# A change to a kernel

A Trainium2 kernel in raw Bass. Each change is traced through the code before it is run; then its result is given, and at the end why.

## The inputs

The reference program's inputs, by name, type and shape:

~~~text
x: float32 [32, 128, 256]
ctx_1024: float32 [32, 128, 256]
L0_ffn_Wr: float32 [256, 8]
L0_ffn_rb: float32 [8]
L0_ffn_W1: float32 [8, 256, 512]
L0_ffn_W2: float32 [8, 512, 256]
L0_ffn_W3: float32 [8, 256, 512]
L0_ffn_Ws1: float32 [256, 512]
L0_ffn_Ws2: float32 [512, 256]
L0_ffn_Ws3: float32 [256, 512]
L1_xattn_w_cq: float32 [256]
L1_xattn_b_cq: float32 []
L1_xattn_w_c: float32 [256]
L1_xattn_b_c: float32 []
L1_xattn_w_q: float32 [256]
L1_xattn_b_q: float32 []
L1_xattn_W_l: float32 [256, 1024]
L1_xattn_b_l: float32 [256]
L1_ffn_W_exp: float32 [256, 1024]
L1_ffn_b_exp: float32 [1024]
L1_ffn_up_weights: float32 [10, 512, 2, 2]
L1_ffn_up_bias: float32 [1024]
L1_ffn_down_weights: float32 [10, 512, 2, 2]
L1_ffn_W_con: float32 [1024, 256]
L1_ffn_b_con: float32 [256]
L1_ffn_down_bias: float32 [256]
~~~

## The kernel

This version passes the check below. Parts that the changes do not touch are left out, as marked.

~~~python
import concourse.bass as bass
from concourse import mybir
from contextlib import ExitStack
F32 = mybir.dt.float32
F16 = mybir.dt.float16
I32 = mybir.dt.int32
ALU = mybir.AluOpType
ACT = mybir.ActivationFunctionType
AX = mybir.AxisListType
MASK_AT, GATE_AT, ROUTED_AT = 16, 22, 48
P = 128
D = 256
C = D // P
EPS = 1e-5
HI, LO = 0, 1
PARTS = ((HI, HI), (HI, LO), (LO, HI))
PS = 4096.0
XS = 64.0
WS = 256.0
ES = 4.0
GS = 16.0
def due(count):
    return not isinstance(count, int) or count > 0
def steps(eng, first, last, lo, hi, unroll, body):
    assert lo % unroll == 0 and hi % unroll == 0
    for t in range(first, lo):
        body(t, t % unroll)
    if hi > lo:
        with eng.Fori(lo // unroll, hi // unroll) as i:
            for u in range(unroll):
                body(i * unroll + u, u)
    for t in range(hi, last):
        body(t, t % unroll)
def stage_on(n):
    return lambda t: not isinstance(t, int) or 0 <= t < n
def upto(t, n):
    return min(t, n) if isinstance(t, int) else t
def build_program(nc, x, ctx_in, Wr, rb, W1, W2, W3, Ws1, Ws2, Ws3, w_cq, b_cq, w_c, b_c, w_q, b_q,
                  WlT, b_l, WexpT, b_exp, up_w, up_bias, dn_w, W_con, b_con, dn_bias, out):
    NB = x.shape[0]
    E = W1.shape[0]
    H = W1.shape[2]
    HC = H // P
    HS = Ws1.shape[1]
    HSC = HS // P
    NH = 16
    DH = D // NH
# ... lines 48 to 53 stand in the diff
    sem = lambda name: ctx.enter_context(nc.semaphore(name))
    sems = lambda name, n: [sem(f"{name}{i}") for i in range(n)]
    per = lambda name, shape, dt=F32: ctx.enter_context(nc.sbuf_tensor(name, shape, dt))
    def dram(name, shape):
        return nc.dram_tensor(name, shape, F32, kind="Internal").ap()
    x1_d = dram("x1_d", (NB, P, D))
    h1_d = dram("h1_d", (NB, P, D))
# ... lines 61 to 67 stand in the diff
        mhalf = per("mhalf", [P, 1])
        epsc = per("epsc", [P, 1])
        spare = per("spare", [1, 3, 32])
        ones = per("ones", [P, P])
        logits = per("logits", [P, NB, E])
        gate = per("gate", [P, TOPK, NB])
        slot = per("slot", [P, TOPK, NB], I32)
        tile_expert = per("tile_expert", [1, NT], I32)
        wm = per("wm", [P, 3, E, 2, C * H], F16)
        shared = ctx.enter_context(ExitStack())
        per = lambda name, shape, dt=F32, scope=shared: scope.enter_context(nc.sbuf_tensor(name, shape, dt))
        stage = per("stage", [P, 3, C * H])
        wsm = per("wsm", [P, 3, 2, C * H], F16)
        turn = [0]
        def take_wait(eng):
            turn[0] = (turn[0] + 1) % 32
            if eng is nc.vector:
                eng.memset(spare[:, 0, turn[0]:turn[0] + 1], 0.0)
            elif eng is nc.scalar:
                eng.copy(spare[:, 2, turn[0]:turn[0] + 1], ones[0:1, 0:1])
            else:
                eng.tensor_tensor(out=spare[:, 1, turn[0]:turn[0] + 1], in0=ones[0:1, 0:1], in1=ones[0:1, 0:1], op=ALU.mult)
        s_ws = sem("s_ws")
        s_wsh = sem("s_wsh")
        s_c = sem("s_c")
        s_zero = sem("s_zero")
        with ExitStack() as ph:
            sb = lambda name, shape, dt=F32: ph.enter_context(nc.sbuf_tensor(name, shape, dt))
# ... lines 96 to 102 left out
            pT = sb("pT", [P, C, 2, HH, P], F16)
            va = sb("va", [P, 2, 2, NH, DH + 1], F16)
# ... lines 105 to 115 left out
            wr = sb("wr", [P, C, E])
# ... lines 117 to 122 left out
            s_wr = sem("s_wr")
            s_k0 = sem("s_k0")
            s_ld = sems("s_ld", 4)
            s_mv1, s_rs1, s_xn = (sem(n) for n in ("s_mv1", "s_rs1", "s_xn"))
            s_mv2, s_rs2, s_h1 = (sem(n) for n in ("s_mv2", "s_rs2", "s_h1"))
            s_tr1, s_ev1, s_bd, s_va = (sem(n) for n in ("s_tr1", "s_ev1", "s_bd", "s_va"))
            s_sc, s_mx, s_exp = (sem(n) for n in ("s_sc", "s_mx", "s_exp"))
            s_pt, s_pth, s_ptl, s_pv = (sem(n) for n in ("s_pt", "s_pth", "s_ptl", "s_pv"))
            s_rc, s_nm, s_x1 = (sem(n) for n in ("s_rc", "s_nm", "s_x1"))
            s_h1t, s_h1e, s_lg, s_lc = (sem(n) for n in ("s_h1t", "s_h1e", "s_lg", "s_lc"))
# ... lines 133 to 135 left out
            with nc.Block() as block:
                @block.sync
                def _(sp):
# ... lines 139 to 154 left out
                    def body(t, k):
                        load(t + 4, k)
                        fill(t, k)
                        if on(t):
                            sp.wait_ge(s_x1, t + 1)
                            sp.dma_start(x1_d[t, :, :], x1[:, k % 2, :]).then_inc(s_x1st[k % 2], 16)
                        if on(t - 1):
                            j = (k - 1) % 2
                            sp.wait_ge(s_h1, t)
                            sp.dma_start(h1_d[t - 1, :, :], h1[:, j, :]).then_inc(s_h1st[j], 16)
                            sp.wait_ge(s_h1e, t)
                            sp.dma_start(h1T_d[t - 1, :, :], h1T[:, j, :, :]).then_inc(s_h1Tst[j], 16)
# ... lines 167 to 171 left out
                    for j in range(2):
                        sp.wait_ge(s_x1st[j], 16 * (NB // 2))
                        sp.wait_ge(s_h1st[j], 16 * (NB // 2))
                        sp.wait_ge(s_h1Tst[j], 16 * (NB // 2))
                @block.gpsimd
                def _(pool):
                    nc.gpsimd.memset(ident[:, :], 1.0).then_inc(s_k0, 1)
# ... lines 179 to 183 left out
                    nc.gpsimd.memset(va[:, :, HI, :, DH:DH + 1], 1.0).then_inc(s_c, 1)
                    nc.gpsimd.memset(va[:, :, LO, :, DH:DH + 1], 0.0).then_inc(s_c, 1)
# ... lines 186 to 200 left out
                    def body(t, k):
# ... lines 202 to 214 left out
                        if on(t + 1):
# ... lines 216 to 224 left out
                            nc.gpsimd.tensor_tensor(out=va[:, a % 2, LO, :, 0:DH], in0=ctx_h,
                                                    in1=va[:, a % 2, HI, :, 0:DH], op=ALU.subtract).then_inc(s_va, 1)
                    steps(pool, *RANGE, body)
                @block.vector
                def _(dve):
# ... lines 230 to 239 left out
                    def weights_rest(t, h):
                        if on(t):
                            dve.wait_ge(s_pth, 2 * t + h + 1)
                            nc.vector.scalar_tensor_tensor(pT[:, h, LO, :, :], PT[:, :, :], PS, pT[:, h, HI, :, :],
                                                           ALU.mult, ALU.subtract).then_inc(s_ptl, 1)
                    def body(t, k):
# ... lines 246 to 251 left out
                        if on(t - 1):
# ... lines 253 to 258 left out
                            nc.vector.tensor_scalar(h1[:, a % 2, :], x1[:, a % 2, :], mv2[:, a, 0:1], rs2[:, a, 1:2],
                                                    ALU.subtract, ALU.mult).then_inc(s_h1, 1)
# ... lines 261 to 267 left out
                        if on(t - 1):
                            dve.wait_ge(s_lg, t)
                            nc.vector.tensor_scalar(logits[:, bass.ds(t - 1, 1), :].rearrange("p o e -> p (o e)"),
                                                    M[:, 0:E], 1.0 / 16.0, None, ALU.mult).then_inc(s_lc, 1)
                        if on(t + 3):
# ... lines 273 to 276 left out
                            nc.vector.tensor_scalar(xn[:, a % 2, :], xb[:, a, :], mv1[:, a, 0:1], rs1[:, a, 1:2],
                                                    ALU.subtract, ALU.mult).then_inc(s_xn, 1)
# ... lines 279 to 294 left out
                def _(act):
                    def body(t, k):
                        def weights_hi(h):
                            if on(t):
# ... lines 299 to 301 left out
                                nc.scalar.mul(pT[:, h, HI, :, :], PT[:, :, :], PS).then_inc(s_pth, 1)
# ... lines 303 to 331 left out
                        if isinstance(t, int) and 0 <= t - (NB - 4) < 3:
                            i = t - (NB - 4)
                            act.wait_ge(s_ws, 48)
                            nc.scalar.mul(wsm[:, i, HI, :], stage[:, i, :], WS).then_inc(s_wsh, 1)
                    steps(act, *RANGE, body)
                @block.tensor
                def _(pe):
# ... lines 339 to 368 left out
                    def body(t, k):
# ... lines 370 to 384 left out
                        if on(t - 1):
                            a = (k - 1) % 2
                            pe.wait_ge(s_h1, t)
                            pe.wait_ge(s_ev1, upto(t + 3, NB))
# ... lines 389 to 404 left out
        with ExitStack() as ph:
# ... lines 406 to 429 left out
            s_rb, s_i, s_v, s_e, s_mm = (sem(n) for n in ("s_rb", "s_i", "s_v", "s_e", "s_mm"))
# ... lines 431 to 443 left out
            s_up, s_sl, s_ml, s_dn, s_ad, s_ix = (sem(n) for n in ("s_up", "s_sl", "s_ml", "s_dn", "s_ad", "s_ix"))
            s_xh3, s_xl3, s_fh, s_fl, s_wh, s_wl = (sem(n) for n in ("s_xh3", "s_xl3", "s_fh", "s_fl", "s_wh", "s_wl"))
# ... lines 446 to 454 left out
            with nc.Block() as block:
                @block.sync
                def _(sp):
                    sp.dma_start(rbb[:, :], rb.rearrange("(o e) -> o e", o=1).broadcast_to([P, E])).then_inc(s_rb, 16)
                    def body(t, k):
                        if onp(t + 1):
                            for n2, kind, e in matrices(t + 1, (k + 1) % 4):
# ... lines 462 to 464 left out
                                sp.dma_start(stage[:, kind, :].rearrange("p (c n) -> p c n", n=w.shape[2]),
                                             w[one(e), :, :].rearrange("o k n -> (o k) n").rearrange(
                                                 "(c p) n -> p c n", p=P)).then_inc(s_st[kind], 16)
# ... lines 468 to 517 left out
                    def body(t, k):
                        up(t, k, 0)
                        down(t - 1, k + 1, 0)
                        up(t, k, 1)
                        down(t - 1, k + 1, 1)
                        if isinstance(t, int) and t == 0:
                            pe.wait_ge(s_i, 5)
                            pe.wait_ge(s_v, MASK_AT)
                            nc.tensor.matmul(R[:, 0, :, :], upper[:, :], mask[:, :, :], start=True, stop=True)
                            nc.tensor.matmul(R[:, 1, :, :], ones[:, :], mask[:, :, :], start=True,
                                             stop=True).then_inc(s_mm, 1)
                    steps(pe, 0, *RANGE3[1:], body)
                @block.scalar
                def _(act):
                    def body(t, k):
# ... lines 533 to 535 left out
                        if onp(t + 1):
# ... lines 537 to 540 left out
                            nc.scalar.mul(hp[:, a % 2, HI, :, :, :], hs[:, a, :, :, :], XS).then_inc(s_xh3, 1)
                        if onp(t - 1):
                            for n2, kind, e in matrices(t - 1, (k - 1) % 4):
                                act.wait_ge(s_st[kind], loads(t - 1, (k - 1) % 4))
                                take_wait(nc.scalar)
                                nc.scalar.mul(wm[:, kind, one(e), HI, :].rearrange("p o n -> p (o n)"),
                                              stage[:, kind, :], WS).then_inc(s_wh, 2)
                        if onp(t):
                            for h in range(2):
# ... lines 550 to 552 left out
                                nc.scalar.activation(sg[:, h, :, :], G[h][:, :, :], ACT.Silu,
                                                     scale=1 / (XS * WS)).then_inc(s_sl, 1)
# ... lines 555 to 557 left out
                                nc.scalar.copy(hh[:, k % 2, HI, 2 * h:2 * h + 2, :], hf[:, h, :, :]).then_inc(s_fh, 1)
                    steps(act, -4, *RANGE3[1:], body)
                @block.vector
                def _(dve):
# ... lines 562 to 566 left out
                    TT, TS, RED = nc.vector.tensor_tensor, nc.vector.tensor_scalar, nc.vector.tensor_reduce
# ... lines 568 to 624 left out
                    def mul(t, k, h):
                        if onp(t):
                            dve.wait_ge(s_sl, 2 * t + h + 1)
                            if due(2 * t - 1 + h):
                                dve.wait_ge(s_fh, 2 * t - 1 + h)
                            nc.vector.scalar_tensor_tensor(hf[:, h, :, :], U[h][:, :, :], ES / (XS * WS),
                                                           sg[:, h, :, :], ALU.mult, ALU.mult).then_inc(s_ml, 1)
                    def rest(t, k, h):
                        if onp(t):
                            dve.wait_ge(s_fh, 2 * t + h + 1)
                            nc.vector.tensor_tensor(hh[:, k % 2, LO, 2 * h:2 * h + 2, :], hf[:, h, :, :],
                                                    hh[:, k % 2, HI, 2 * h:2 * h + 2, :], ALU.subtract).then_inc(s_fl, 1)
# ... lines 637 to 643 left out
                    def body(t, k):
                        if onp(t + 1):
                            a = (k + 1) % 4
                            dve.wait_ge(s_xh3, t + 2)
                            nc.vector.scalar_tensor_tensor(hp[:, a % 2, LO, :, :, :], hs[:, a, :, :, :], XS,
                                                           hp[:, a % 2, HI, :, :, :], ALU.mult,
                                                           ALU.subtract).then_inc(s_xl3, 1)
                        if onp(t - 1):
                            for n2, kind, e in matrices(t - 1, (k - 1) % 4):
                                dve.wait_ge(s_wh, n2 + 2)
                                nc.vector.scalar_tensor_tensor(
                                    wm[:, kind, one(e), LO, :].rearrange("p o n -> p (o n)"), stage[:, kind, :], WS,
                                    wm[:, kind, one(e), HI, :].rearrange("p o n -> p (o n)"), ALU.mult,
                                    ALU.subtract).then_inc(s_wl, 2)
                        mul(t, k, 0)
                        rest(t, k, 0)
                        add(t - 1, (k - 1) % 4, 0)
                        mul(t, k, 1)
                        rest(t, k, 1)
                        add(t - 1, (k - 1) % 4, 1)
                        if isinstance(t, int) and t == -1:
                            choose()
                        if isinstance(t, int) and t == 0:
                            place()
                    steps(dve, -4, *RANGE3[1:], body)
                @block.gpsimd
                def _(pool):
                    nc.gpsimd.iota(revi[:, :], pattern=[[-1, E]], base=E, channel_multiplier=0,
                                   allow_small_or_imprecise_dtypes=True).then_inc(s_i, 1)
                    nc.gpsimd.iota(tid[:, :], pattern=[[1, NT]], base=0, channel_multiplier=0,
# ... lines 674 to 679 left out
                    pool.wait_ge(s_zero, 16 * (NT // 2))
                    pool.wait_ge(s_v, ROUTED_AT)
                    def rows(t, k):
                        if onp(t):
# ... lines 684 to 686 left out
                            nc.gpsimd.tensor_copy(ix[:, k, :, :], slot[:, :, bass.ds(t * 2, 2)]).then_inc(s_ix, 1)
                    def body(t, k):
                        rows(t + 1, (k + 1) % 4)
                        if onp(t):
                            pool.wait_ge(s_ix, t + 1)
                            pool.wait_ge(s_ht[k], (t - k) * 4 + 16)
                            take_wait(nc.gpsimd)
                            for i in range(2):
                                for j in range(TOPK):
                                    nc.gpsimd.indirect_dma_start(
                                        out=xs_d[:, :],
                                        out_offset=bass.IndirectOffsetOnAxis(ap=ix[:, k, j, i:i + 1], axis=0),
                                        in_=ht[:, k, i, :], in_offset=None).then_inc(s_scat[k], 16)
                    steps(pool, -1, NP, 4, NP - 4, 4, body)
                    for k in range(4):
                        pool.wait_ge(s_scat[k], 64 * (NP // 4))
        shared.close()
        per = lambda name, shape, dt=F32: ctx.enter_context(nc.sbuf_tensor(name, shape, dt))
        wut = per("wut", [P, FC, D + 1])
        wdn = per("wdn", [P, FC, D])
        bup = per("bup", [P, FC])
        wl = per("wl", [P, 4 * C, D])
        wmax = per("wmax", [P, 4])
        wexp = per("wexp", [P, 3, 2], I32)
        wscale = per("wscale", [P, 2, 2], I32)
        wdesc = per("wdesc", [P, 2])
        with ExitStack() as ph:
# ... lines 714 to 722 stand in the diff
            by = sb("by", [P, 2, F // 2])
            bdiag = sb("bdiag", [P, 2, F])
# ... lines 725 to 893 stand in the diff
                    pool.dma_start(wut[:, :, 0:D], WexpT.rearrange("(c p) d -> p c d", p=P)).then_inc(s_bl, 16)
                    pool.dma_start(wut[:, :, D], cols(b_exp), allow_slow_non_contiguous=True).then_inc(s_bl, 16)
                    pool.dma_start(ub[:, :], cols(up_bias), allow_slow_non_contiguous=True).then_inc(s_bl, 16)
                    pool.dma_start(wdn[:, :, :], W_con.rearrange("(c p) d -> p c d", p=P)).then_inc(s_bl, 16)
                    pool.dma_start(wl[:, :, :], WlT.rearrange("(c p) d -> p c d", p=P)).then_inc(s_bl, 16)
                    NS = P.bit_length() - 1
                    for j, w in enumerate((up_w, dn_w)):
                        for i in range(3):
                            pool.dma_start(big[:, j, i, :, :], w[NS + i].rearrange("(q p) i j -> p q (i j)", p=P),
                                           allow_slow_non_contiguous=True).then_inc(s_bl, 16)
                    plan = [(up_w, s, 0) for s in range(NS)] + [(dn_w, s, 1) for s in reversed(range(NS))]
                    count = [0]
                    TT = nc.gpsimd.tensor_tensor
# ... lines 907 to 911 left out
                    def link(ins):
                        count[0] += 1
                        ins.then_inc(s_bo, 1)
                        pool.wait_ge(s_bo, count[0])
                    def rotate(a, b, w, flip, t):
                        aa, ab, ba, bb = (0, 2, 1, 3) if flip else (0, 1, 2, 3)
                        TT(out=t[0], in0=w(aa), in1=a, op=ALU.mult).then_inc(s_bo, 1)
                        TT(out=t[1], in0=w(ab), in1=b, op=ALU.mult).then_inc(s_bo, 1)
                        TT(out=t[2], in0=w(ba), in1=a, op=ALU.mult).then_inc(s_bo, 1)
                        count[0] += 3
                        link(TT(out=t[3], in0=w(bb), in1=b, op=ALU.mult))
                        TT(out=a, in0=t[0], in1=t[1], op=ALU.add).then_inc(s_bo, 1)
                        count[0] += 1
                        link(TT(out=b, in0=t[2], in1=t[3], op=ALU.add))
                    def between_blocks(mat, width, j, i):
                        st = 2 ** i
                        for q in range(FC // 2):
                            a = q // st * 2 * st + q % st
                            rotate(mat[:, a, :], mat[:, a + st, :],
                                   lambda f: big[:, j, i, q, f:f + 1].broadcast_to([P, width]), j == 1,
                                   [bt4[:, x, 0:width] for x in range(4)])
# ... lines 933 to 935 left out
                    for j in range(2):
                        link(TT(out=bdiag[:, j, :].rearrange("p (b n) -> p b n", n=P),
                                in0=ident[:, :].unsqueeze(1).broadcast_to([P, FC, P]),
                                in1=ones[:, :].unsqueeze(1).broadcast_to([P, FC, P]), op=ALU.mult))
                    for n, (w, s, j) in enumerate(plan):
                        st = 2 ** s
                        pool.wait_ge(s_bw[n % 2], 16 * (n // 2 + 1))
                        v = bdiag[:, j, :].rearrange("p (k i s) -> p k i s", i=2, s=st)
                        c = bw[:, n % 2, :, :].rearrange("p (k s) f -> p k s f", s=st)
                        rotate(v[:, :, 0, :], v[:, :, 1, :], lambda f: c[:, :, :, f], j == 1,
                               [x[:, y, :].rearrange("p (k s) -> p k s", s=st) for x in (bt, by) for y in range(2)])
                        if n + 2 < len(plan):
                            load(n + 2)
# ... lines 949 to 961 stand in the diff
            sb = lambda name, shape, dt=F32: ph.enter_context(nc.sbuf_tensor(name, shape, dt))
            ps_ = lambda name, shape: ph.enter_context(nc.psum_tensor(name, shape, F32))
            ax = sb("ax", [P, 3, 2, D])
            cx = sb("cx", [P, 3, 2, D])
            yg = sb("yg", [P, 2, 2, TOPK, D])
            x2 = sb("x2", [P, 2, 2, D])
            st5 = sb("st5", [P, 2, 2, 6])
            mv5 = sb("mv5", [P, 2, 2, 2])
            rs5 = sb("rs5", [P, 2, 2, 2])
            sh5 = sb("sh5", [P, 2, 2])
# ... lines 972 to 1001 left out
            s_w5, s_b5 = sem("s_w5"), sem("s_b5")
            s_ax, s_cx, s_yg, s_x3st = sems("s_ax", 3), sems("s_cx", 3), sems("s_yg", 2), sems("s_x3st", 2)
            s_y1, s_x2, s_st5, s_mv5, s_ve5, s_rs5, s_sh5, s_c5, s_tp5 = (
                sem(f"s5_{n}") for n in ("y1", "x2", "st", "mv", "ve", "rs", "sh", "c5", "tp"))
            s_cw, s_qT, s_cT, s_S, s_nm, s_m5, s_pa, s_pr, s_pn, s_A, s_aT, s_U, s_uT, s_vT = (
                sem(f"s5_{n}") for n in ("cw", "qT", "cT", "S", "nm", "m5", "pa", "pr", "pn", "A", "aT", "U", "uT", "vT"))
            s_M, s_gm, s_be, s_br, s_qs, s_qn, s_wz, s_Z, s_xb, s_x3 = (
                sem(f"s5_{n}") for n in ("M", "gm", "be", "br", "qs", "qn", "wz", "Z", "xb", "x3"))
            wup, wdp = wm[:, 0, 0:C, :, :], wm[:, 1, 0:2, :, :]
            s_wt6, s_we6 = sem("s_wt6"), sem("s_we6")
# ... lines 1012 to 1017 left out
            with nc.Block() as block:
# ... lines 1019 to 1086 left out
                def _(dve):
                    TT, TS, STT = nc.vector.tensor_tensor, nc.vector.tensor_scalar, nc.vector.scalar_tensor_tensor
# ... lines 1089 to 1103 left out
                    for i in range(FC):
                        c, n = i * 2 // FC, i * 2 % FC * P
                        dve.wait_ge(s_whi, BASE_H + i + 1)
                        STT(wup[:, c, LO, n:n + 2 * P], Z5[i % 2][:, 0, :], wscale[:, 0, 0:1].bitcast(F32),
                            wup[:, c, HI, n:n + 2 * P], ALU.mult, ALU.subtract).then_inc(s_we6, 1)
# ... lines 1109 to 1139 left out
                    def row_max(p):
                        if 0 <= p < NP:
                            dve.wait_ge(s_S, p + 1)
                            RED(nm5[:, p % 2, :], S5[:, :, :], AX.X, ALU.max, negate=True).then_inc(s_nm, 1)
# ... lines 1144 to 1182 left out
                    def global_max(p):
                        if 0 <= p < NP:
# ... lines 1185 to 1187 left out
                            RED(gm5[:, p % 2, :], M5[:, :, :], AX.X, ALU.max, negate=True).then_inc(s_gm, 1)
# ... lines 1189 to 1205 left out
                    for i in range(2):
                        dve.wait_ge(s_whi, BASE_H + FC + i + 1)
                        STT(wdp[:, i, LO, :], half(wdn, i), wscale[:, 0, 1:2].bitcast(F32), wdp[:, i, HI, :],
                            ALU.mult, ALU.subtract).then_inc(s_we6, 1)
                @block.scalar
                def _(act):
# ... lines 1212 to 1236 left out
                    def scaled(p):
                        if 0 <= p < NP:
# ... lines 1239 to 1245 left out
                            nc.scalar.copy(qT[:, p % 2, :, :, :], Tq[:, :, :, :]).then_inc(s_qT, 1)
                    def plain(p):
                        if 0 <= p < NP:
# ... lines 1249 to 1251 left out
                            nc.scalar.copy(cT[:, p % 3, :, :, :], Tc[:, :, :, :]).then_inc(s_cT, 1)
                    def attention(p):
                        if 0 <= p < NP:
# ... lines 1255 to 1257 left out
                            nc.scalar.copy(aT[:, p % 2, :, :], A5[:, :, :]).then_inc(s_aT, 1)
                    def attended(p):
                        if 0 <= p < NP:
# ... lines 1261 to 1264 left out
                            nc.scalar.copy(uT[:, p % 2, :, :, :], U5[:, :, :, :]).then_inc(s_uT, 1)
# ... lines 1266 to 1282 left out
                    for i in range(2):
                        nc.scalar.mul(wdp[:, i, HI, :], half(wdn, i), wscale[:, 0, 1:2].bitcast(F32)).then_inc(s_whi, 1)
# ... lines 1285 to 1349 left out
                    def transpose_rows(p):
                        if 0 <= p < NP:
                            pe.wait_ge(s_c5, 2 * p + 2)
                            pe.wait_ge(s_cx[p % 3], 16 * (p // 3 + 1))
                            if p >= 1:
                                pe.wait_ge(s_cT, p)
                                pe.wait_ge(s_qT, p)
                            for j in range(2):
                                for c in range(C):
                                    nc.tensor.transpose(Tc[:, c, j, :], c5[:, p % 2, j, c * P:(c + 1) * P], ident[:, :])
                            for j in range(2):
                                for c in range(C):
                                    last = nc.tensor.transpose(Tq[:, c, j, :], cx[:, p % 3, j, c * P:(c + 1) * P], ident[:, :])
                            last.then_inc(s_tp5, 1)
# ... lines 1364 to 1383 left out
        with ExitStack() as ph:
# ... lines 1385 to 1398 left out
            s_b6 = sem("s_b6")
            s_w6, BASE_W = s_ws, 48
            s_l6, BASE_L = s_ld, 32 * (NB // 4)
            s_mv6, s_rs6, s_n6, s_t6, s_e6, s_h6, s_g6, s_y6, s_a6, s_o6 = (
                sem(f"s6_{i}") for i in range(10))
# ... lines 1404 to 1407 left out
            with nc.Block() as block:
# ... lines 1409 to 1411 left out
                    def body(t, k):
                        if onp(t + 4):
                            if due(2 * t + 2):
                                sp.wait_ge(s_o6, 2 * t + 2)
                            sp.dma_start(x6[:, k, :, :], x3_d[bass.ds((t + 4) * 2, 2), :, :].rearrange("t p n -> p t n")
                                         ).then_inc(s_l6[k], 16)
                        if isinstance(t, int) and t == -2:
                            sp.dma_start(bo6[:, 0, :], as_rows(b_con)).then_inc(s_w6, 16)
                            sp.dma_start(bo6[:, 1, :], as_rows(dn_bias)).then_inc(s_w6, 16)
                        if onp(t):
                            sp.wait_ge(s_o6, 2 * t + 2)
                            sp.dma_start(out[bass.ds(t * 2, 2), :, :].rearrange("t p n -> p t n"),
                                         o6[:, k % 2, :, :]).then_inc(s_ost[k % 2], 16)
# ... lines 1425 to 1429 left out
                    def body(t, k):
                        if onp(t + 2):
                            a = (k + 2) % 4
                            pool.wait_ge(s_mv6, 4 * t + 12)
                            nc.gpsimd.tensor_tensor(out=rs6[:, a, :, 0:1], in0=mv6[:, a, :, 1:2],
                                                    in1=epsc[:, :].unsqueeze(1).broadcast_to([P, 2, 1]), op=ALU.add).then_inc(s_rs6, 1)
                            pool.wait_ge(s_rs6, 2 * t + 5)
                            nc.gpsimd.tensor_tensor(out=rs6[:, a, :, 1:2], in0=rs6[:, a, :, 0:1],
                                                    in1=mhalf[:, :].unsqueeze(1).broadcast_to([P, 2, 1]),
                                                    op=ALU.pow).then_inc(s_rs6, 1)
                        if isinstance(t, int) and t == -1:
                            pool.wait_ge(s_w6, 32 + BASE_W)
                            nc.gpsimd.tensor_tensor(out=bo6[:, 2, :], in0=bo6[:, 0, :], in1=bo6[:, 1, :],
                                                    op=ALU.add).then_inc(s_b6, 1)
                    steps(pool, *RANGE6, body)
                @block.vector
                def _(dve):
# ... lines 1447 to 1464 left out
                    def body(t, k):
# ... lines 1466 to 1468 left out
                        if onp(t + 1):
# ... lines 1470 to 1473 left out
                            for j in range(2):
                                nc.vector.tensor_scalar(n6[:, a % 2, j, :], x6[:, a, j, :], mv6[:, a, j, 0:1],
                                                        rs6[:, a, j, 1:2], ALU.subtract, ALU.mult).then_inc(s_n6, 1)
                        for q in range(FC // 2):
                            if q == 2 and onp(t + 1):
                                for j in range(2):
                                    a = (k + 1) % 2
                                    dve.wait_ge(s_x6h, 2 * t + 3 + j + BASE_X)
                                    nc.vector.scalar_tensor_tensor(T6s[:, a, LO, :, j, :], T6[j][:, :, :], XS,
                                                                   T6s[:, a, HI, :, j, :], ALU.mult,
                                                                   ALU.subtract).then_inc(s_e6, 1)
# ... lines 1485 to 1497 left out
                    def body(t, k):
                        for q in range(FC // 2):
                            if q == 2 and onp(t + 1):
                                for j in range(2):
                                    act.wait_ge(s_t6, 2 * t + 3 + j)
                                    if due(FC * t):
                                        act.wait_ge(s_h6, FC * t)
                                    nc.scalar.mul(T6s[:, (k + 1) % 2, HI, :, j, :], T6[j][:, :, :], XS).then_inc(s_x6h, 1)
                            if onp(t):
                                for j in range(2):
                                    b = 2 * q + j
                                    act.wait_ge(s_h6, FC * t + b + 1)
                                    act.wait_ge(s_gl, FC // 2 * (t - 1) + q + 1 + BASE_G)
                                    nc.scalar.activation(gf[:, q, j, :], H6[b % 4][:, :], ACT.Gelu, bias=bup[:, b:b + 1],
                                                         scale=wdesc[:, 0:1]).then_inc(s_g6, 1)
                                act.wait_ge(s_g6, FC * t + 2 * q + 2)
                                if due(2 * t - 2):
                                    act.wait_ge(s_y6, 2 * t - 2)
                                nc.scalar.mul(g6[:, k % 2, HI, 2 * q:2 * q + 2, :], gf[:, q, :, :], GS).then_inc(s_gh, 1)
# ... lines 1517 to 1552 left out
                    def body(t, k):
                        up(t, k, 0)
                        up(t, k, 1)
                        down(t - 1, k + 1, 0, 0)
                        up(t, k, 2)
                        up(t, k, 3)
                        tr(t + 1, k + 1)
                        down(t - 1, k + 1, 0, 1)
                        up(t, k, 4)
                        up(t, k, 5)
                        down(t - 1, k + 1, 1, 0)
                        up(t, k, 6)
                        up(t, k, 7)
                        down(t - 1, k + 1, 1, 1)
# ... lines 1567 to 1591 left out
~~~

## The check

Each version is built for the chip and then run in the instruction-level simulator with its race detector on. The run must end, and the outputs must be finite and agree with the reference within bounds. A version can fail by a data race, a semaphore race, a deadlock, NaN or inf, wrong values, a read of memory that it has not written, or a refusal by the build. The simulator fills memory that was never written with NaN and refuses most reads of bytes that still belong to an earlier tile. The race detector takes semaphore waits and drains, with what follows from them, as order. Queue order serves between TensorE's matmuls and transposes, except in the row-tile case below; on another engine it does not order a compute instruction's write after an earlier compute instruction's read, whatever the distance. It also counts as data races, when nothing orders them, two engines on one PSUM bank and 32-partition quadrant, reads included; two matmuls from different row tiles of one tiling mode into one bank and quadrant; and two Pool instructions in which different Q7 cores both read or both write the same 16 partitions, the cores being counted from each operand's start partition. A wait on an engine's compute instruction covers its earlier compute instructions. Most reads of SBUF or PSUM bytes last written under another tensor's name are refused, padding included.

## Change 1, to the kernel above

~~~diff
--- before.py
+++ after.py
@@ -48,6 +48,7 @@
     HH = NH // C
     TOPK = 2
     NT = NB * TOPK + E
+    NE = (NB * TOPK * P + E * (P - 1)) // P
     F = WexpT.shape[0]
     FC = F // P
     ctx = ExitStack()
@@ -61,7 +62,7 @@
     h1T_d = dram("h1T_d", (NB, P, C * P))
     acc_d = dram("acc_d", (NB, P, D))
     xs_d = dram("xs_d", (NT * P, D))
-    ys_d = dram("ys_d", (NT * P, D))
+    ys_d = dram("ys_d", (NE * P, D))
     x3_d = dram("x3_d", (NB, P, D))
     with ctx:
         ident = per("ident", [P, P])
@@ -714,9 +715,9 @@
             sb = lambda name, shape, dt=F32: ph.enter_context(nc.sbuf_tensor(name, shape, dt))
             xe = sb("xe", [P, 4, D])
             xT = sb("xT", [P, 2, 2, C, P], F16)
-            sg4 = sb("sg4", [P, 2, H])
-            he = sb("he", [P, 2, H])
-            hT = sb("hT", [P, 2, 2, HC, P], F16)
+            sg4 = sb("sg4", [P, 2, HC, P])
+            hf4 = sb("hf4", [P, 2, HC, P])
+            hh4 = sb("hh4", [P, 2, 2, HC, P], F16)
             ye = sb("ye", [P, 2, D])
             bw = sb("bw", [P, 2, F // 2, 4])
             bt = sb("bt", [P, 2, F // 2])
@@ -725,169 +726,162 @@
             big = sb("big", [P, 2, 3, FC // 2, 4])
             bt4 = sb("bt4", [P, 4, D + 1])
             ub = sb("ub", [P, FC])
-            Ue = [ph.enter_context(nc.psum_tensor(f"Ue{i}", [P, H], F32)) for i in range(2)]
-            Ge = [ph.enter_context(nc.psum_tensor(f"Ge{i}", [P, H], F32)) for i in range(2)]
-            XB = ph.enter_context(nc.psum_tensor("XB", [P, 4, P], F32))
-            HT = ph.enter_context(nc.psum_tensor("HT", [P, HC, P], F32))
-            YB = [ph.enter_context(nc.psum_tensor(f"YB{i}", [P, 2, D], F32)) for i in range(2)]
-            XT, Ye = XB[:, 0:C, :], [y[:, 0, :] for y in YB]
-            Wf, Bf = [y[:, 1, :] for y in YB], XB[:, C, 0:FC]
+            Ue = [ph.enter_context(nc.psum_tensor(f"Ue{i}", [P, HC, P], F32)) for i in range(2)]
+            Ge = [ph.enter_context(nc.psum_tensor(f"Ge{i}", [P, HC, P], F32)) for i in range(2)]
+            XT = ph.enter_context(nc.psum_tensor("XT", [P, C, P], F32))
+            Ye = [ph.enter_context(nc.psum_tensor(f"Ye{i}", [P, D], F32)) for i in range(2)]
+            WB = ph.enter_context(nc.psum_tensor("WB", [P, 2, D], F32))
+            Wf, Bf = WB[:, 0, :], WB[:, 1, 0:FC]
             s_xe = sems("s_xe", 4)
             s_xt, s_xte, s_g, s_u, s_sl4, s_he = (sem(n) for n in ("s_xt", "s_xte", "s_g", "s_u", "s_sl4", "s_he"))
-            s_hT, s_hTe, s_ye, s_yc = (sem(n) for n in ("s_hT", "s_hTe", "s_ye", "s_yc"))
+            s_hl4, s_ye, s_yc = (sem(n) for n in ("s_hl4", "s_ye", "s_yc"))
             s_yst = sems("s_yst", 2)
             s_xh4, s_hh4 = sem("s_xh4"), sem("s_hh4")
             s_bl, s_bo = sem("s_bl"), sem("s_bo")
             s_bm, s_bv = sem("s_bm"), sem("s_bv")
             FOLD_AT = 2 + 14 * 6 + 3 * FC // 2 * 6
             FOLDED_AT = FOLD_AT + 3 * FC // 2 * 6 + 1
-            LATE = 64
-            MID = 44
+            MID, LATE = 47, 64
             s_bw = sems("s_bw", 2)
-            on4 = stage_on(NT)
-            RANGE4 = (-4, NT + 2, 4, NT - 4, 4)
             with nc.Block() as block:
                 @block.sync
                 def _(sp):
-                    def body(t, k):
-                        if on4(t + 4):
-                            if due(t + 1):
+                    for t in range(-4, NE + 1):
+                        if 0 <= t + 4 < NE:
+                            if t >= 0:
                                 sp.wait_ge(s_xt, t + 1)
-                            sp.dma_start(xe[:, k, :], xs_d[bass.ds((t + 4) * P, P), :]).then_inc(s_xe[k], 16)
-                        if on4(t - 1):
-                            j = (k - 1) % 2
+                            sp.dma_start(xe[:, t % 4, :], xs_d[(t + 4) * P:(t + 5) * P, :]).then_inc(s_xe[t % 4], 16)
+                        if t >= 1:
                             sp.wait_ge(s_yc, t)
-                            sp.dma_start(ys_d[bass.ds((t - 1) * P, P), :], ye[:, j, :]).then_inc(s_yst[j], 16)
-                    steps(sp, *RANGE4, body)
+                            sp.dma_start(ys_d[(t - 1) * P:t * P, :], ye[:, (t - 1) % 2, :]).then_inc(s_yst[(t - 1) % 2], 16)
                     for j in range(2):
-                        sp.wait_ge(s_yst[j], 16 * (NT // 2))
+                        sp.wait_ge(s_yst[j], 16 * ((NE + 1 - j) // 2))
                 @block.tensor
                 def _(pe):
-                    def xtr(t, k):
-                        if on4(t):
-                            pe.wait_ge(s_xe[k % 4], (t - k % 4) * 4 + 16)
-                            if due(t):
+                    def transpose_rows(t):
+                        if t < NE:
+                            pe.wait_ge(s_xe[t % 4], 16 * (t // 4 + 1))
+                            if t >= 1:
                                 pe.wait_ge(s_xte, t)
                             for c in range(C):
-                                last = nc.tensor.transpose(XT[:, c, :], xe[:, k % 4, c * P:(c + 1) * P], ident[:, :])
+                                last = nc.tensor.transpose(XT[:, c, :], xe[:, t % 4, c * P:(c + 1) * P], ident[:, :])
                             last.then_inc(s_xt, 1)
-                    experts = {}
-                    expert = lambda t: pe.value_load(tile_expert[0:1, bass.ds(t, 1)], min_val=0, max_val=E - 1)
-                    def product(bank, left, kind, e, chunks, width):
-                        for i, (xp, wp) in enumerate(PARTS):
-                            for c in range(chunks):
-                                last = nc.tensor.matmul(bank, left[:, xp, c, :],
-                                                        wm[:, kind, bass.ds(e, 1), wp, c * width:(c + 1) * width],
-                                                        start=i == 0 and c == 0, stop=i == 2 and c == chunks - 1)
+                    def hidden(bank, t, kind, e):
+                        for b in range(HC):
+                            for i, (wp, xp) in enumerate(PARTS):
+                                for c in range(C):
+                                    last = nc.tensor.matmul(
+                                        bank[:, b, :],
+                                        wm[:, kind, bass.ds(e, 1), wp, c * H + b * P:c * H + (b + 1) * P].rearrange(
+                                            "p o n -> p (o n)"),
+                                        xT[:, t % 2, xp, c, :], start=i == 0 and c == 0, stop=i == 2 and c == C - 1)
                         return last
-                    def body(t, k):
-                        if isinstance(t, int) and t < 0:
-                            if t == -1:
-                                xtr(0, 0)
-                            return
-                        a, b = k % 2, (k - 1) % 2
-                        before = experts.get(k - 1)
-                        if before is None and on4(t - 1):
-                            before = expert(t - 1)
-                        experts.clear()
-                        e = experts[k] = expert(t) if on4(t) else None
-                        if on4(t - 1):
-                            pe.wait_ge(s_he, t)
-                            if due(t - 1):
-                                pe.wait_ge(s_hTe, t - 1)
-                            for c in range(HC):
-                                last = nc.tensor.transpose(HT[:, c, :], he[:, b, c * P:(c + 1) * P], ident[:, :])
-                            last.then_inc(s_hT, 1)
-                        if on4(t):
+                    def fold(i):
+                        if i:
+                            pe.wait_ge(s_bv, i + i // FC)
+                        b, w = i % FC, (wut, wdn)[i // FC]
+                        nc.tensor.matmul(Wf, bdiag[:, i // FC, b * P:(b + 1) * P], w[:, b, 0:D],
+                                         start=True, stop=True).then_inc(s_bm, 1)
+                    transpose_rows(0)
+                    before = None
+                    for t in range(NE + 1):
+                        e = pe.value_load(tile_expert[0:1, t:t + 1], min_val=0, max_val=E - 1) if t < NE else None
+                        if t < NE:
                             pe.wait_ge(s_xte, t + 1)
-                            if due(t - 1):
+                            if t >= 2:
                                 pe.wait_ge(s_sl4, t - 1)
-                            product(Ge[a][:, :], xT[:, a, :, :, :], 0, e, C, H).then_inc(s_g, 1)
-                        xtr(t + 1, k + 1)
-                        if on4(t):
-                            if due(t - 1):
+                            hidden(Ge[t % 2], t, 0, e).then_inc(s_g, 1)
+                        if t == MID:
+                            pe.wait_ge(s_bo, FOLD_AT)
+                            for b in range(FC):
+                                nc.tensor.matmul(Bf[:, b:b + 1], bdiag[:, 0, b * P:(b + 1) * P], wut[:, b, D:D + 1],
+                                                 start=True, stop=True).then_inc(s_bm, 1)
+                        if MID < t <= MID + FC:
+                            fold(2 * (t - MID) - 2)
+                        transpose_rows(t + 1)
+                        if t < NE:
+                            if t >= 2:
                                 pe.wait_ge(s_he, t - 1)
-                            product(Ue[a][:, :], xT[:, a, :, :, :], 1, e, C, H).then_inc(s_u, 1)
-                        if on4(t - 1):
-                            pe.wait_ge(s_hTe, t)
-                            if due(t - 2):
+                            hidden(Ue[t % 2], t, 1, e).then_inc(s_u, 1)
+                        if MID < t <= MID + FC:
+                            fold(2 * (t - MID) - 1)
+                        if t >= 1:
+                            pe.wait_ge(s_hl4, t)
+                            if t >= 3:
                                 pe.wait_ge(s_yc, t - 2)
-                            product(Ye[b], hT[:, b, :, :, :], 2, before, HC, D).then_inc(s_ye, 1)
-                    steps(pe, RANGE4[0], MID, RANGE4[2], MID, 4, body)
-                    pe.wait_ge(s_bo, FOLD_AT)
-                    pe.wait_ge(s_xte, MID + 1)
-                    pe.wait_ge(s_yc, MID - 1)
-                    for b in range(FC):
-                        nc.tensor.matmul(Bf[:, b:b + 1], bdiag[:, 0, b * P:(b + 1) * P], wut[:, b, D:D + 1],
-                                         start=True, stop=True).then_inc(s_bm, 1)
-                    for i in range(2 * FC):
-                        b, w = i % FC, (wut, wdn)[i // FC]
-                        if i >= 2:
-                            pe.wait_ge(s_bv, i - 1)
-                        nc.tensor.matmul(Wf[i % 2], bdiag[:, i // FC, b * P:(b + 1) * P], w[:, b, 0:D],
-                                         start=True, stop=True).then_inc(s_bm, 1)
-                    pe.wait_ge(s_bv, 2 * FC + 1)
-                    steps(pe, MID, RANGE4[1], MID, RANGE4[3], 4, body)
+                            for i, (hp_, wp) in enumerate(PARTS):
+                                for b in range(HC):
+                                    last = nc.tensor.matmul(Ye[(t - 1) % 2][:, :], hh4[:, (t - 1) % 2, hp_, b, :],
+                                                            wm[:, 2, bass.ds(before, 1), wp, b * D:(b + 1) * D],
+                                                            start=i == 0 and b == 0, stop=i == 2 and b == HC - 1)
+                            last.then_inc(s_ye, 1)
+                        before = e
                 @block.scalar
                 def _(act):
-                    def body(t, k):
-                        if on4(t - 1):
-                            act.wait_ge(s_hT, t)
-                            if due(t - 2):
-                                act.wait_ge(s_ye, t - 2)
-                            nc.scalar.copy(hT[:, (k - 1) % 2, HI, :, :], HT[:, :, :]).then_inc(s_hh4, 1)
-                        if on4(t):
+                    for t in range(-1, NE):
+                        if t >= 0:
                             act.wait_ge(s_g, t + 1)
-                            if due(t - 1):
+                            if t >= 2:
                                 act.wait_ge(s_he, t - 1)
-                            nc.scalar.activation(sg4[:, k % 2, :], Ge[k % 2][:, :], ACT.Silu,
+                            nc.scalar.activation(sg4[:, t % 2, :, :], Ge[t % 2][:, :, :], ACT.Silu,
                                                  scale=1 / (XS * WS)).then_inc(s_sl4, 1)
-                        if on4(t + 1):
+                        if t + 1 < NE:
                             act.wait_ge(s_xt, t + 2)
-                            if due(t):
+                            if t >= 1:
                                 act.wait_ge(s_u, t)
-                            nc.scalar.mul(xT[:, (k + 1) % 2, HI, :, :], XT, XS).then_inc(s_xh4, 1)
-                    steps(act, *RANGE4, body)
+                            nc.scalar.mul(xT[:, (t + 1) % 2, HI, :, :], XT[:, :, :], XS).then_inc(s_xh4, 1)
+                        if t >= 0:
+                            act.wait_ge(s_he, t + 1)
+                            if t >= 2:
+                                act.wait_ge(s_ye, t - 1)
+                            nc.scalar.copy(hh4[:, t % 2, HI, :, :], hf4[:, t % 2, :, :]).then_inc(s_hh4, 1)
                 @block.vector
                 def _(dve):
                     STT = nc.vector.scalar_tensor_tensor
-                    def body(t, k):
-                        if on4(t - 1):
-                            j = (k - 1) % 2
-                            dve.wait_ge(s_hh4, t)
-                            nc.vector.tensor_tensor(hT[:, j, LO, :, :], HT[:, :, :], hT[:, j, HI, :, :],
-                                                    ALU.subtract).then_inc(s_hTe, 1)
-                        if on4(t + 1):
-                            j = (k + 1) % 2
+                    def folded(i):
+                        b, w = i % FC, (wut, wdn)[i // FC]
+                        dve.wait_ge(s_bm, FC + i + 1)
+                        nc.vector.tensor_copy(w[:, b, 0:D], Wf).then_inc(s_bv, 1)
+                    def folded_bias():
+                        dve.wait_ge(s_bm, FC)
+                        nc.vector.tensor_copy(wut[:, :, D], Bf).then_inc(s_bv, 1)
+                    def largest(i, w):
+                        dve.wait_ge(s_bv, 2 * FC + 1)
+                        nc.vector.tensor_reduce(wmax[:, i:i + 1], w[:, :, 0:D], AX.XY, ALU.max,
+                                                apply_absolute_value=True).then_inc(s_bv, 1)
+                    for t in range(-1, NE + 1):
+                        if MID < t <= MID + FC:
+                            folded(2 * (t - MID) - 2)
+                        if t + 1 < NE:
                             dve.wait_ge(s_xh4, t + 2)
-                            STT(xT[:, j, LO, :, :], XT, XS, xT[:, j, HI, :, :],
+                            STT(xT[:, (t + 1) % 2, LO, :, :], XT[:, :, :], XS, xT[:, (t + 1) % 2, HI, :, :],
                                 ALU.mult, ALU.subtract).then_inc(s_xte, 1)
-                        if on4(t):
+                        if 0 <= t < NE:
                             dve.wait_ge(s_sl4, t + 1)
                             dve.wait_ge(s_u, t + 1)
-                            if due(t - 1):
-                                dve.wait_ge(s_hT, t - 1)
-                            STT(he[:, k % 2, :], Ue[k % 2][:, :], ES / (XS * WS), sg4[:, k % 2, :],
+                            if t >= 2:
+                                dve.wait_ge(s_hl4, t - 1)
+                            STT(hf4[:, t % 2, :, :], Ue[t % 2][:, :, :], ES / (XS * WS), sg4[:, t % 2, :, :],
                                 ALU.mult, ALU.mult).then_inc(s_he, 1)
-                        if on4(t - 1):
-                            j = (k - 1) % 2
+                        if MID < t <= MID + FC:
+                            folded(2 * (t - MID) - 1)
+                        if t == MID + FC // 2:
+                            folded_bias()
+                        if 0 <= t < NE:
+                            dve.wait_ge(s_hh4, t + 1)
+                            nc.vector.tensor_tensor(hh4[:, t % 2, LO, :, :], hf4[:, t % 2, :, :], hh4[:, t % 2, HI, :, :],
+                                                    ALU.subtract).then_inc(s_hl4, 1)
+                        if t >= 1:
                             dve.wait_ge(s_ye, t)
-                            if due((t - 1 - j) * 8):
-                                dve.wait_ge(s_yst[j], (t - 1 - j) * 8)
-                            nc.vector.tensor_scalar(ye[:, j, :], Ye[j], 1 / (ES * WS), None,
+                            if t >= 3:
+                                dve.wait_ge(s_yst[(t - 1) % 2], 16 * ((t - 1) // 2))
+                            nc.vector.tensor_scalar(ye[:, (t - 1) % 2, :], Ye[(t - 1) % 2][:, :], 1 / (ES * WS), None,
                                                     ALU.mult).then_inc(s_yc, 1)
-                    steps(dve, RANGE4[0], MID, RANGE4[2], MID, 4, body)
-                    for i in range(2 * FC):
-                        b, w = i % FC, (wut, wdn)[i // FC]
-                        dve.wait_ge(s_bm, FC + i + 1)
-                        nc.vector.tensor_copy(w[:, b, 0:D], Wf[i % 2]).then_inc(s_bv, 1)
-                    nc.vector.tensor_copy(wut[:, :, D], Bf).then_inc(s_bv, 1)
-                    steps(dve, MID, LATE, MID, LATE, 4, body)
-                    dve.wait_ge(s_bo, FOLDED_AT)
-                    for i, w in enumerate((wut, wdn)):
-                        nc.vector.tensor_reduce(wmax[:, i:i + 1], w[:, :, 0:D], AX.XY, ALU.max,
-                                                apply_absolute_value=True).then_inc(s_bv, 1)
-                    steps(dve, LATE, RANGE4[1], LATE, RANGE4[3], 4, body)
+                        if t == MID + FC:
+                            largest(1, wdn)
+                        if t == LATE:
+                            dve.wait_ge(s_bo, FOLDED_AT)
+                            largest(0, wut)
                 @block.gpsimd
                 def _(pool):
                     cols = lambda a: a.rearrange("(c p) -> p c", p=P)
@@ -949,13 +943,13 @@
                     for i in reversed(range(3)):
                         between_blocks(wdn, D, 1, i)
                     assert count[0] == FOLD_AT, count
-                    pool.wait_ge(s_bv, 2 * FC + 1)
+                    pool.wait_ge(s_bv, FC + 1)
                     for i in range(3):
                         between_blocks(wut, D + 1, 0, i)
                     link(TT(out=bup[:, :], in0=wut[:, :, D], in1=ub[:, :], op=ALU.add))
                     assert count[0] == FOLDED_AT, count
-                    for i in range(2):
-                        pool.wait_ge(s_bv, 2 * FC + 2 + i)
+                    for i in (1, 0):
+                        pool.wait_ge(s_bv, 2 * FC + 3 - i)
                         nc.gpsimd.partition_all_reduce(wmax[:, 2 + i:3 + i], wmax[:, i:i + 1], P,
                                                        bass.bass_isa.ReduceOp.max).then_inc(s_bo, 1)
         with ExitStack() as ph:
~~~

### Trace

1. Hunks in order.
   - Hunk 1 adds `NE = (NB * TOPK * P + E * (P - 1)) // P`.
   - Hunk 2 cuts `ys_d` to `NE * P` rows.
   - Hunk 3 reshapes `sg4`, replaces `he` by `hf4` and `hT` by `hh4`.
   - Hunk 4 redoes PSUM (`Ue`, `Ge`, `XT`, `Ye`, `WB`), adds `s_hl4`, drops `s_hT`/`s_hTe`, sets `MID, LATE = 47, 64`, and rewrites the sync, tensor, scalar and vector programs as unrolled loops over `NE`. Hidden products come out transposed, and folds are spread over iterations.
   - Hunk 5 changes the Pool waits on `s_bv` and the order of the two all-reduces.

2. Sizes. `wup[:, c, LO, n:n + 2 * P]` with FC = 8 reaches column 1024 = C*H, so H = 512 and HC = 4. The sizes NB = 32, E = 8 fit the constants: NT = 72, NE = (8192 + 1016)//128 = 71. Can more than 71 tiles be needed? The sum of ceil(n_e/128) is at most (sum n_e + 8·127)/128 = 71.9, so 71 cover the packed slots. All 71 blocks of `ys_d` are stored, so a gather of packed slots reads written rows. The placement code itself is left out.

3. Space. `sg4` and `hf4` are 2·512·4 = 4096 bytes each, and `hh4` is 2·2·4·128·2 = 4096, equal to the buffers they replace. PSUM holds four 2 KiB tensors, `XT` 1 KiB, two `Ye` of 1 KiB and `WB` 2 KiB. With a bank each that is 8 banks. Whether small tensors get a bank of their own is the allocator's matter, and the printed lines do not settle it. The layout counts exactly to 8 with padding.

4. Loads and stores. At t = -4..-1 tiles 0..3 go to slots 0..3. At t = 0 tile 4 waits `s_xt` ≥ 1, and PE has then finished with slot 0. PE waits `16 * (t // 4 + 1)`: tile 4 needs 32, correct. The store of tile t-1 waits `s_yc` ≥ t. The final waits are 16·36 for j = 0 and 16·35 for j = 1, matching 36 even and 35 odd tiles.

5. Do hidden products compute the right thing? `lhsT` is the weight block [128 in, 128 hidden] and `rhs` is `xT[:, t % 2, xp, c, :]` [128 in, 128 tokens]. The output is [hidden, token] at `bank[:, b, :]`, 128 fp32 columns. Column `c * H + b * P` matches the (c, n) layout of `wm`. Both operands are fp16. The rearranged one-expert slice is a 2-D view starting on partition 0.

6. Four groups share one bank, each with a start. A start clears the bank's written bits, as the Trainium skill's PSUM page states, but keeps data. Group b issues all six matmuls before b+1 starts, so no open group loses its sum.

7. Down product: `hh4[:, ., hp_, b, :]` is [hidden, token], contracted with `wm[..., b * D:(b + 1) * D]`, giving [token, D]. No transpose of the hidden tile is now required. Scales are as before: XS·WS removed, ES applied, then 1/(ES·WS).

8. First trips. PE transposes tile 0; ACT at t = -1 sees `s_xt` ≥ 1 and writes HI; DVE at t = -1 sees `s_xh4` ≥ 1, writes LO, `s_xte` = 1. PE t = 0 runs Ge, then `transpose_rows(1)` with `s_xte` ≥ 1, then Ue. ACT t = 0 writes `sg4`, then HI of tile 1. DVE t = 0 writes LO of tile 1 and then `hf4`. ACT copies HI after `s_he` ≥ 1, and DVE subtracts after `s_hh4` ≥ 1. PE t = 1 waits `s_hl4` ≥ 1 for Ye. No wait points forward in a circle.

9. Slot reuse at t = 20.
   - `Ge[0]`: `s_sl4` ≥ 19, tile 18 read.
   - `Ue[0]`: `s_he` ≥ 19.
   - `sg4[0]`: `s_he` ≥ 19.
   - `hf4[0]`: `s_hl4` ≥ 19, which follows the ACT copy through `s_hh4`.
   - `hh4[0]` HI: `s_ye` ≥ 19; LO follows `s_hh4` ≥ 21.
   - `xT[1]` for tile 21: `s_u` ≥ 20, so tile 19's two products are done.
   - `Ye[1]` for tile 19: `s_yc` ≥ 18, tile 17 read.
   - `ye[1]`: `s_yst[1]` ≥ 16·9, tiles 1..17.

   The removed waits on `s_hT`, `s_hTe` guarded the removed `HT`, `he` and `hT`.

10. `XT`: could ACT and DVE read its bank together? DVE waits `s_xh4` ≥ t+2, raised by that very ACT read. PE refills only after `s_xte`.

11. The fold shares `WB` between `Wf` and `Bf`, so does a DVE read meet a PE write? At t = 47 eight `Bf` matmuls bring `s_bm` to 8. At t = 48 fold(0) raises it to 9, and `folded(0)` waits 9 and sets `s_bv` = 1; fold(1) waits 1. Through t = 51, fold(7) waits `s_bv` ≥ 7, `folded(7)` waits `s_bm` ≥ 16 and gives 8, then `folded_bias` gives 9. fold(8) at t = 52 waits `8 + 8 // 8` = 9, so the bias read is finished before PE writes the bank. fold(15) waits 16; `folded(15)` gives 17.

12. Could this interleave deadlock? DVE t = 48 starts with `folded(0)`, needing PE's Ge(48) and fold(0). Ge(48) needs `s_xte` ≥ 49, given by DVE t = 47, and `s_sl4` ≥ 47. Transpose 49, Ue(48) and fold(1) then need only the load of tile 49, `s_he` ≥ 47 and `s_bv` ≥ 1. DVE's `folded(1)` sits after `hf4` of 48, whose `s_u` ≥ 49 precedes fold(1) on PE. Ye(47) needs `s_hl4` ≥ 48 from DVE t = 47. Progress holds.

13. Fold data: PE's `s_bo` ≥ FOLD_AT follows Pool's work on `bdiag` and `wdn`. Pool resumes on `wut` at `s_bv` ≥ 9, when blocks 0..7 and the bias are written; later folds touch only `wdn`. The bias product reads column D before any overwrite.

14. Maxima: at t = 55 `largest(1, wdn)` waits 17 and gives 18; at t = 64, after FOLDED_AT, `largest(0, wut)` gives 19. Pool waits 2·8 + 3 - 1 = 18 for column 1, then 19 for column 0. Both match, and t = 64 is below NE + 1.

15. Last trip: t = 71 skips hidden work, PE does Ye(70), DVE copies it, `s_yc` = 71, sync stores it. `value_load` stops at 70.

16. Open matters: `BASE_X`, `BASE_G` and `BASE_H` are set in left-out lines. If one counted a phase-4 semaphore by NT it would now be one short, but nothing printed shows that. The 71 unrolled `value_load` calls need registers to be reused; `before = e` keeps only two values live.

17. The riskiest new access is `folded_bias` reading `WB` beside the folds, closed by `pe.wait_ge(s_bv, i + i // FC)`. No fault stands in the printed lines, so a pass is forecast, with leftover risk in bank padding, the unseen bases and registers.

Verdict before the run: it passes the check (chance of passing: 80 in 100).

### Result

The version passed the check. It also gave the right result on a Trainium2 chip.

## Why change 1 passed

A near version failed with a data race:

~~~text
RaceCondition: Single-core race (core 0)
READ(wdn) without proper synchronization with prior op WRITE(wdn) which is DVE instruction #938, but this READ is only synchronized with DVE instructions through #937.
Prior Instruction I-29362 : DVE TensorCopy wait:S[s_bm]>=24 out=[dt.float32@wdn_set+1792:[[2048, 128], [1, 256]]] in=[dt.float32@WB_set:[[512, 128], [1, 256]]]  update:S[s_bv]++1
Current Instruction I-29368 : DVE TensorReduce out=[dt.float32@wmax_set+1:[[4, 128], [1, 1]]] in=[dt.float32@wdn_set:[[2048, 128], [256, 8], [1, 256]]] op=AluOpType.max axis=AxisListType.XY apply_absolute_value=True  update:S[s_bv]++1
~~~

From that version to this one:

~~~diff
--- before.py
+++ after.py
@@ -49,4 +49,5 @@
     TOPK = 2
     NT = NB * TOPK + E
+    NE = (NB * TOPK * P + E * (P - 1)) // P
     F = WexpT.shape[0]
     FC = F // P
@@ -62,5 +63,5 @@
     acc_d = dram("acc_d", (NB, P, D))
     xs_d = dram("xs_d", (NT * P, D))
-    ys_d = dram("ys_d", (NT * P, D))
+    ys_d = dram("ys_d", (NE * P, D))
     x3_d = dram("x3_d", (NB, P, D))
     with ctx:
@@ -741,5 +742,4 @@
             FOLD_AT = 2 + 14 * 6 + 3 * FC // 2 * 6
             FOLDED_AT = FOLD_AT + 3 * FC // 2 * 6 + 1
-            NE = (NB * TOPK * P + E * (P - 1)) // P
             MID, LATE = 47, 64
             s_bw = sems("s_bw", 2)
@@ -847,4 +847,5 @@
                         nc.vector.tensor_copy(wut[:, :, D], Bf).then_inc(s_bv, 1)
                     def largest(i, w):
+                        dve.wait_ge(s_bv, 2 * FC + 1)
                         nc.vector.tensor_reduce(wmax[:, i:i + 1], w[:, :, 0:D], AX.XY, ALU.max,
                                                 apply_absolute_value=True).then_inc(s_bv, 1)
~~~

The easiest place to break is `largest(1, wdn)` at t = 55. Eight `tensor_copy` instructions, `folded(8)` to `folded(15)`, write `wdn` on the vector engine, and a reduce on the same engine then reads all eight blocks. The line that keeps it right is `dve.wait_ge(s_bv, 2 * FC + 1)`: 16 block copies and one bias copy bring `s_bv` to 17, so the read follows the last copy's completion.

The near version lacks that line. Its message pairs the copy waiting `S[s_bm]>=24` (FC + 15 + 1, so `folded(15)`), DVE #938, with the TensorReduce on `wdn`, ordered only through #937. That #937 is the `hf4` product issued just before, covered through `s_he` and `s_hh4`, is likely.

The rule is the check's: waits and drains, with what follows from them, give order; queue order serves between TensorE's matmuls and transposes, except in the row-tile case, and does not order a VectorE read after an earlier VectorE write. The Trainium skill's VectorE page agrees that program order does not make a same-engine read after write safe, though it measured that one intervening DVE op removed the stale read. Two DVE ops stand between here, so harm on a chip is open; the near version there is not run.

Before the change both reduces stood behind `dve.wait_ge(s_bo, FOLDED_AT)`, which Pool reached only after `pool.wait_ge(s_bv, 2 * FC + 1)`. The change lowers that to `FC + 1` and moves the `wdn` reduce ahead of the `s_bo` wait.

The trace in hindsight. The forecast was right. Step 14 comes nearest: it recounts that `largest(1, wdn)` "waits 17 and gives 18", which is correct, but treats this as bookkeeping for Pool and never asks whether the DVE read of `wdn` follows the DVE copies. Step 17 names `folded_bias` and `pe.wait_ge(s_bv, i + i // FC)` instead, a real hazard that is closed, but not the one the near run exposed. Sizes in step 2 were inferred from constants; the message's `wdn` pattern, 8 blocks of 256, supports FC = 8 and D = 256. The pass settles the doubts on bank padding, registers and the left-out bases in step 16 for this build.

To carry over. To carry over, when a change moves a VectorE reduction ahead of a cross-engine wait, or lowers that wait's count, check that a wait or an explicit drain still covers the VectorE writes whose bytes the reduction reads.
